# A change to a kernel

A Trainium2 kernel in raw Bass. Each change is traced through the code before it is run; then its result is given, and at the end why.

## The inputs

From the reference program:

~~~python
kernel_name = 'mk_dlrm_tower_d1_rec_r8_5b49fd'
~~~

The reference program's inputs, by name, type and shape:

~~~text
dense_ctx: float32 [512, 16]
ids: int32 [512, 32]
tbl_0: float32 [12500, 64]
tbl_1: float32 [125000, 64]
tbl_2: float32 [1000, 64]
tbl_3: float32 [12500, 64]
tbl_4: float32 [125000, 64]
tbl_5: float32 [1250, 64]
tbl_6: float32 [12500, 64]
tbl_7: float32 [1250, 64]
tbl_8: float32 [12500, 64]
tbl_9: float32 [125000, 64]
tbl_10: float32 [1250, 64]
tbl_11: float32 [1000, 64]
tbl_12: float32 [1000, 64]
tbl_13: float32 [1000, 64]
tbl_14: float32 [12500, 64]
tbl_15: float32 [1000, 64]
tbl_16: float32 [1250, 64]
tbl_17: float32 [1250, 64]
tbl_18: float32 [12500, 64]
tbl_19: float32 [1250, 64]
tbl_20: float32 [12500, 64]
tbl_21: float32 [1000, 64]
tbl_22: float32 [1250, 64]
tbl_23: float32 [1250, 64]
tbl_24: float32 [12500, 64]
tbl_25: float32 [1000, 64]
tbl_26: float32 [1000, 64]
tbl_27: float32 [1000, 64]
tbl_28: float32 [1250, 64]
tbl_29: float32 [1000, 64]
tbl_30: float32 [1000, 64]
tbl_31: float32 [1000, 64]
W_top1: float32 [272, 512]
b_top1: float32 [512]
W_top2: float32 [512, 256]
b_top2: float32 [256]
W_top3: float32 [256, 1]
L0_rec_W0: float32 [128, 1024]
L0_rec_b0: float32 [128]
L0_rec_W1: float32 [128, 2048]
L0_rec_b1: float32 [128]
L0_rec_W2: float32 [128, 2048]
L0_rec_b2: float32 [128]
~~~

## The kernel

This version passes the check below.

~~~python
from contextlib import ExitStack
import concourse.bass as bass
from concourse import mybir
FP32 = mybir.dt.float32
INT32 = mybir.dt.int32
ALU = mybir.AluOpType
ACT = mybir.ActivationFunctionType
B, NF, K = 512, 32, 64
C = 64
P = 128
Q = 32
DENSE = 16
BANK = 512
GROUPS = B // P
TILES = 8
SMP = 2 * TILES
STEPS = B // SMP
PAIRS = STEPS // 2
QUARTERS = 4
FQ = NF // QUARTERS
HF = NF // 2
D_COLS, L_COLS = 160, 128
X_AT = D_COLS + L_COLS
HALF = X_AT + HF
PROD = X_AT
BLOCKS = PROD // Q
ROW = 40
SHIFT = (0, 12, 24, 16)
SLOTS = 2 * D_COLS
A_COLS = L_COLS + HF
NS = NF + 1
W_SEQUENCE = ("w1d",) * 4 + ("x0",) + ("w0t",) * 3 + ("w1h",) * 2 + ("x1",) + ("w0z",) * 4 + ("v",) + ("x2",) \
    + ("d",) + ("w2c",) * 4 + ("x3",)
W_BANKS = sum(w[0] != "x" for w in W_SEQUENCE)
NTH = [W_SEQUENCE[:k].count(w) for k, w in enumerate(W_SEQUENCE)]
NSMALL = 9
NLATE = 6
Z0_CHUNKS = ((0, 6), (6, 11), (11, HF))
T_BY_ACT, T_BY_DVE = (0, 2, 4, 6, 7), (1, 3, 5)
NA, ND = len(T_BY_ACT), len(T_BY_DVE)
LOOKUP_PAIRS = (GROUPS - 1) * QUARTERS // 2
HALF_B = B // 2
def dlrm_tower(nc, dense_ctx, ids, tables, W_top1, b_top1, W_top2, b_top2, W_top3,
               W0, b0, W1, b1, W2, b2, y_out):
    ctx = ExitStack()
    with ctx:
        def sb(name, shape, dt=FP32):
            return ctx.enter_context(nc.sbuf_tensor(name, shape, dt))
        def ps(name, shape):
            return ctx.enter_context(nc.psum_tensor(name, shape, FP32))
        def sem(name):
            return ctx.enter_context(nc.semaphore(name))
        X_flat = sb("X", [P, B // 2 * NF])
        X_fields = X_flat[:, :].rearrange("p (t f) -> p t f", f=NF)
        X_halves = X_flat[:, :].rearrange("p (u f) -> p u f", f=HF)
        G1_all = X_flat[:, :].rearrange("p (n y s) -> p n y s", n=STEPS, s=SMP)
        prod = sb("prod", [P, 2 * SMP * HALF])
        by_tile = [prod[:, :].rearrange("p (e t v c) -> p e t v c", e=2, v=2, c=HALF)[:, e] for e in range(2)]
        by_half = [p.rearrange("p t v c -> p (t v) c") for p in by_tile]
        fields = sb("fields", [P, 2, TILES, NS])
        PT = sb("PT", [P, SMP * PROD])
        PT_blocks = PT[:, :].rearrange("p (t b r) -> p t b r", t=TILES, r=Q)
        T_flat = sb("T_sb", [P, SLOTS * SMP])
        T_slots = T_flat[:, :].rearrange("p (c s) -> p c s", s=SMP)
        G2_flat = sb("G2_sb", [P, HF * B])
        G2_sb = G2_flat[:, :].rearrange("p (y b) -> p y b", y=HF)
        G2_parts = sb("G2_parts", [P, 2, HF * SMP])
        E_q = sb("E_q", [P, FQ, K])
        H_sb = sb("H_sb", [P, 2 * BANK])
        H_T = sb("H_T", [P, TILES, C])
        W1d = sb("W1d", [P, NF, C])
        W1h = sb("W1h", [P, HF, C])
        W2c = sb("W2c", [P, HF, P])
        W0T = sb("W0T", [P, 2 * BLOCKS, C])
        W0z = sb("W0z", [P, NF, C])
        V_T = sb("V_T", [P, 4, P])
        kept = sb("kept", [P, STEPS, NS * 4])
        b1_all = sb("b1_all", [P, C])
        ident = sb("ident", [P, P])
        ids_0 = sb("ids_0", [P, NF], INT32)
        ids_g = sb("ids_g", [P, NF], INT32)
        Wt3 = sb("Wt3", [P, 2])
        dT = sb("dT", [P, B])
        b0_col = sb("b0_col", [P, 1])
        zb = sb("zb", [P, 3])
        zb64 = sb("zb64", [P, 3])
        bt1 = sb("bt1", [P, 4])
        bt2 = sb("bt2", [P, 2])
        E_0 = G2_flat[:, 0:NF * K].rearrange("p (z k) -> p z k", z=NF)
        W1_raw = G2_flat[:, 2048:4096].rearrange("p (i z) -> p i z", z=NF)
        W2_raw = G2_flat[:, 4096:6144].rearrange("p (i z) -> p i z", z=NF)
        W0_raw = G2_flat[:, 6144:7168].rearrange("p (i z) -> p i z", z=NF)
        W2_b1 = T_flat[:, 0:2048].rearrange("p (i z) -> p i z", z=NF)
        W0_sym = T_flat[0:C, 2048:2048 + 2 * PROD]
        d_raw = T_flat[:, 2624:2624 + GROUPS * DENSE].rearrange("p (g d) -> p g d", g=GROUPS)
        V_raw = T_flat[:, 2752:2752 + NF]
        Wt1 = prod[:, 0:1024].rearrange("p (a n) -> p a n", a=2)
        Wt2 = prod[:, 1024:2048].rearrange("p (a n) -> p a n", a=4)
        Wt1d = prod[:, 2048:2048 + P]
        zA = T_flat[:, 0:512]
        zB = T_flat[:, 512:1024]
        h1 = T_flat[:, 1024:3072].rearrange("p (m b) -> p m b", m=4)
        h2 = T_flat[:, 3072:4096].rearrange("p (m b) -> p m b", m=2)
        y_sb = T_flat[0:1, 4096:4608]
        z0_high = T_flat[0:C, 4608:5120]
        psT = ps("psT", [P, 4, BANK])
        psX = ps("psX", [P, 4, BANK])
        small_in, late_in = sem("small_in"), sem("late_in")
        b1_in = sem("b1_in")
        w0_in, w1_in, w2_in, d_in = sem("w0_in"), sem("w1_in"), sem("w2_in"), sem("d_in")
        d_spread = sem("d_spread")
        zeroed = sem("zeroed")
        v_products, v_raw = sem("v_products"), sem("v_raw")
        ids0_in, idsg_in = sem("ids0_in"), sem("idsg_in")
        identity = sem("identity")
        w0_sym = sem("w0_sym")
        zb_ready = sem("zb_ready")
        w_tr, w_evac = sem("w_tr"), sem("w_evac")
        first_rows = [sem(f"first_rows{q}") for q in range(QUARTERS)]
        rows_in = sem("rows_in")
        lookups_begun = sem("lookups_begun")
        x_tr = sem("x_tr")
        x_evac = [sem(f"x_evac{k}") for k in range(2)]
        px_ready, pt_ready = sem("px_ready"), sem("pt_ready")
        h_ready, h_evac, h_tr, ht_ready = sem("h_ready"), sem("h_evac"), sem("h_tr"), sem("ht_ready")
        t_ready, t_free = sem("t_ready"), sem("t_free")
        t_by_act, t_by_dve, t_stored = sem("t_by_act"), sem("t_by_dve"), sem("t_stored")
        g0_ready, g0_evac = sem("g0_ready"), sem("g0_evac")
        g1_sent = sem("g1_sent")
        turns = sem("turns")
        g2_ready, g2_copied, g2_added = sem("g2_ready"), sem("g2_copied"), sem("g2_added")
        z0_ready, z1_ready, z2_ready = sem("z0_ready"), sem("z1_ready"), sem("z2_ready")
        za_evac, zb_evac, z0_evac = sem("za_evac"), sem("zb_evac"), sem("z0_evac")
        h1_ready, h1_evac = sem("h1_ready"), sem("h1_evac")
        h2_ready, h2_evac = sem("h2_ready"), sem("h2_evac")
        y_ready, y_evac, y_sent = sem("y_ready"), sem("y_evac"), sem("y_sent")
        block = ctx.enter_context(nc.Block())
        def x_copy(copy, odd, bank, first_tile, first_field):
            rows = psX[C * odd:C * odd + C, bank, :].rearrange("p (a h s) -> p h s a", h=2, s=C)
            to = X_fields[:, bass.ds(first_tile, C), bass.ds(first_field + odd, FQ // 2, step=2)]
            for h in range(2):
                last = copy(to[C * h:C * h + C], rows[:, h])
            last.then_inc(x_evac[odd], 1)
        T_BANKS = [psT[:, 2:4], psX[:, 0:2], psX[:, 2:4], psT[:, 0:2], psT[:, 2:4], psX[:, 0:2], psT[:, 0:2], psT[:, 2:4]]
        Z0_BANKS = [psT[:, 2:4, 0:P], psX[:, 1:4:2, 0:P]]
        def t_copy(copy, t):
            return copy(T_slots[:, :, 2 * t:2 * t + 2], T_BANKS[t][:, :, 0:SLOTS].rearrange("p h c -> p c h"))
        @block.sync
        def _(sp):
            sp.dma_start(ids_0[:, :], ids[0:P, :]).then_inc(ids0_in, 16)
            sp.dma_start(W1_raw.rearrange("p i z -> p (i z)"), W1).then_inc(w1_in, 16)
            sp.dma_start(W0_raw.rearrange("p i z -> p (i z)"), W0).then_inc(w0_in, 16)
            sp.dma_start(W2_raw.rearrange("p i z -> p (i z)"), W2).then_inc(w2_in, 16)
            sp.dma_start(d_raw, dense_ctx.rearrange("(g p) d -> p g d", p=P)).then_inc(d_in, 16)
            sp.dma_start(b1_all[:, :], b1[0:C].unsqueeze(0).broadcast_to([P, C])).then_inc(b1_in, 16)
            sp.dma_start(b0_col[0:C, :], b0[0:C].unsqueeze(1)).then_inc(small_in, 16)
            for r in (slice(0, C), slice(C, P)):
                sp.dma_start(zb[r, 0:1], b0[C:P].unsqueeze(1)).then_inc(small_in, 16)
                sp.dma_start(zb[r, 1:2], b1[C:P].unsqueeze(1)).then_inc(small_in, 16)
            sp.dma_start(zb[:, 2:3], b2.unsqueeze(1)).then_inc(small_in, 16)
            sp.dma_start(Wt3[:, :], W_top3.rearrange("(a p) o -> p (a o)", p=P),
                         allow_slow_non_contiguous=True).then_inc(small_in, 16)
            sp.dma_start(bt1[:, :], b_top1.rearrange("(m p) -> p m", p=P),
                         allow_slow_non_contiguous=True).then_inc(small_in, 16)
            sp.dma_start(bt2[:, :], b_top2.rearrange("(m p) -> p m", p=P),
                         allow_slow_non_contiguous=True).then_inc(small_in, 16)
            sp.sem_inc(t_free, 1)
            sp.wait_ge(w_evac, W_BANKS)
            for m in range(1, 4):
                sp.dma_start(dT[Q * m:Q * m + DENSE, :], dT[0:DENSE, :]).then_inc(d_spread, 16)
            def keep_g1(n):
                sp.wait_ge(t_stored, n + 1)
                for v in range(2):
                    first = SMP * (D_COLS * v + L_COLS)
                    sp.dma_start(X_flat[C * v:C * v + C, bass.ds(n * (HF * SMP), HF * SMP)],
                                 T_flat[0:C, first:first + HF * SMP]).then_inc(g1_sent, 16)
                sp.wait_ge(g1_sent, 32 * (n + 1))
                sp.sem_inc(t_free, 1)
            with sp.Fori(0, STEPS - 1) as n:
                keep_g1(n)
            sp.dma_start(Wt1, W_top1[0:2 * P, :].rearrange("(a p) n -> p a n", p=P)).then_inc(late_in, 16)
            for m in range(4):
                sp.dma_start(Wt1d[Q * m:Q * m + DENSE, :],
                             W_top1[2 * P:2 * P + DENSE, P * m:P * m + P]).then_inc(late_in, 16)
            sp.dma_start(Wt2, W_top2.rearrange("(a p) n -> p a n", p=P)).then_inc(late_in, 16)
            keep_g1(STEPS - 1)
            sp.wait_ge(y_evac, 1)
            sp.dma_start(y_out.rearrange("b o -> o b"), y_sb).then_inc(y_sent, 16)
            sp.wait_ge(y_sent, 16)
        @block.gpsimd
        def _(pool):
            nc.gpsimd.memset(ident[:, :], 0.0).then_inc(identity, 1)
            pool.wait_ge(identity, 1)
            nc.gpsimd.affine_select(out=ident[:, :], in_=ident[:, :], compare_op=ALU.not_equal, fill=1.0,
                                    base=0, pattern=[[-1, P]], channel_multiplier=1).then_inc(identity, 1)
            pool.wait_ge(ids0_in, 16)
            for z in range(NF):
                nc.gpsimd.indirect_dma_start(
                    out=E_0[:, z, :], out_offset=None, in_=tables[z],
                    in_offset=bass.IndirectOffsetOnAxis(ap=ids_0[:, z:z + 1], axis=0),
                ).then_inc(first_rows[z // FQ], 16)
            def lookups(g, q):
                if q == 0:
                    pool.wait_ge(x_tr, QUARTERS * g)
                    pool.sem_inc(lookups_begun, 1)
                    pool.dma_start(ids_g[:, :], ids[bass.ds(g * P, P), :]).then_inc(idsg_in, 16)
                    pool.wait_ge(idsg_in, 16 * g)
                else:
                    pool.wait_ge(x_tr, QUARTERS * g + q)
                pool.sem_inc(lookups_begun, 1)
                for z in range(FQ * q, FQ * q + FQ):
                    nc.gpsimd.indirect_dma_start(
                        out=E_q[:, z - FQ * q, :], out_offset=None, in_=tables[z],
                        in_offset=bass.IndirectOffsetOnAxis(ap=ids_g[:, z:z + 1], axis=0),
                    ).then_inc(rows_in, 16)
            with pool.Fori(1, GROUPS) as g:
                for q in range(QUARTERS):
                    lookups(g, q)
        @block.tensor
        def _(pe):
            mm = nc.tensor.matmul
            def transposed_to(out, rows, first, eye):
                n = rows.shape[1]
                return mm(out[first:first + n], rows, eye, start=True, stop=True, tile_position=(0, first))
            def x_transposes(rows, bank):
                for a in range(FQ // 2):
                    last = nc.tensor.transpose(psX[:, bank, P * a:P * a + P],
                                               rows[:, 2 * a:2 * a + 2, :].rearrange("s f k -> s (f k)"),
                                               ident[:, :])
                last.then_inc(x_tr, 1)
            def weight_bank(what, k, bank):
                if what == "w1d":
                    for zz in range(8):
                        for part in range(2):
                            last = transposed_to(bank[:, C * zz:C * zz + C], W1_raw[:, 0:C, 8 * k + zz], C * part,
                                                 ident[:, 0:C])
                if what == "w1h":
                    for zz in range(8):
                        for part in range(2):
                            last = transposed_to(bank[:, C * zz:C * zz + C], W1_raw[:, 0:C, HF * part + 8 * k + zz],
                                                 C * part, ident[:, C:P])
                if what == "w0t":
                    for b in range(8 * k, min(8 * k + 8, 2 * BLOCKS)):
                        for q in range(4):
                            last = transposed_to(bank[:, C * (b % 8):C * (b % 8) + C],
                                                 W0_sym[:, Q * b:Q * b + Q], Q * q, ident[0:C, 0:C])
                if what == "w0z":
                    for yy in range(8):
                        for j in range(4):
                            last = transposed_to(bank[:, C * yy:C * yy + C], W0_raw[:, :, 8 * k + yy], Q * j,
                                                 ident[:, C:P])
                if what == "v":
                    for j in range(4):
                        last = transposed_to(bank[:, 0:P], V_raw, Q * j, ident[:, :])
                if what == "d":
                    for g in range(GROUPS):
                        last = nc.tensor.transpose(bank[0:DENSE, P * g:P * g + P], d_raw[:, g, :], ident[:, :])
                if what == "w2c":
                    for a in range(4):
                        for part in range(2):
                            last = transposed_to(bank[:, P * a:P * a + P], W2_raw[:, 0:C, HF * part + 4 * k + a],
                                                 C * part, ident[:, :])
                last.then_inc(w_tr, 1)
            pe.wait_ge(identity, 2)
            banks = 0
            for place, what in enumerate(W_SEQUENCE):
                if what[0] == "x":
                    q = int(what[1])
                    pe.wait_ge(first_rows[q], 16 * FQ)
                    x_transposes(E_0[:, FQ * q:FQ * q + FQ, :], q)
                    continue
                if banks >= 4:
                    pe.wait_ge(w_evac, banks - 3)
                needs, value = {"w1d": (w1_in, 16), "w1h": (w1_in, 16), "w0t": (w0_sym, 1), "w0z": (w0_in, 16),
                                "v": (v_raw, 1), "d": (d_in, 16), "w2c": (w2_in, 16)}[what]
                pe.wait_ge(needs, value)
                weight_bank(what, NTH[place], psT[:, banks % 4, :])
                banks += 1
            def h_matmuls(m):
                pe.wait_ge(pt_ready, m + 1)
                pe.sem_inc(turns, 1)
                for blk in range(BLOCKS):
                    for q in range(4):
                        r = slice(Q * q, Q * q + Q)
                        for v in range(2):
                            last = mm(psX[C * v:C * v + C, q, 0:TILES * Q], W0T[r, BLOCKS * v + blk, :],
                                      PT_blocks[r, :, BLOCKS * v + blk, :],
                                      start=(blk == 0), stop=(blk == BLOCKS - 1), tile_position=(Q * q, C * v))
                last.then_inc(h_ready, 1)
            def h_transposes(m):
                pe.wait_ge(h_evac, m + 1)
                for t in range(TILES):
                    at = P * (t % 4)
                    last = nc.tensor.transpose(psX[:, t // 4, at:at + P], H_sb[:, P * t:P * t + P], ident[:, :])
                last.then_inc(h_tr, 1)
            def g0_matmuls(m, e):
                for t in range(TILES):
                    for h in range(2):
                        x = fields[C * h:C * h + C, e, t, :]
                        j, q = t % 4, t // 4
                        last = mm(psX[Q * j:Q * j + Q, 2 + h, NS * q:NS * (q + 1)], x[:, 0:NF], x,
                                  start=True, stop=True, tile_position=(C * h, Q * j))
                last.then_inc(g0_ready, 1)
            def t_matmuls(n, e):
                for t in range(TILES):
                    if t == 2:
                        pe.wait_ge(g0_evac, n + 1)
                    if t == 3:
                        pe.wait_ge(g2_copied, n + 1)
                    if t == 4:
                        pe.wait_ge(t_by_act, NA * n + 1)
                    if t in (5, 6):
                        pe.wait_ge(t_by_dve, ND * n + t - 4)
                    if t == 7:
                        pe.wait_ge(t_by_act, NA * n + 3)
                    pe.sem_inc(turns, 1)
                    for h in range(2):
                        r = slice(C * h, C * h + C)
                        weights = H_T[r, t, :]
                        out = T_BANKS[t][:, h, 0:SLOTS]
                        mm(out[0:C].rearrange("p (v c) -> p v c", v=2)[:, :, 0:A_COLS], weights,
                           by_tile[e][r, t, :, D_COLS:D_COLS + A_COLS], start=True, stop=True,
                           tile_position=(C * h, 0))
                        last = mm(out[C:P], weights, by_tile[e][r, t, :, 0:D_COLS], start=True, stop=True,
                                  tile_position=(C * h, C))
                    last.then_inc(t_ready, 1)
            def g2_matmuls(n, first, last_k):
                if first == 0:
                    pe.wait_ge(t_by_act, NA * (n + 1))
                    pe.wait_ge(t_by_dve, ND * (n + 1))
                    pe.sem_inc(t_stored, 1)
                low, high = slice(0, C), slice(C, P)
                cross = T_slots[low, :, :].rearrange("p (v c) s -> p v c s", v=2)[:, :, 0:L_COLS, :]
                for k in range(first, last_k):
                    start, stop = k == 0, k == HF - 1
                    mm(psT[low, 0, 0:HF * SMP], W1d[low, HF + k, :],
                       cross.rearrange("p v (z y) s -> p v z y s", y=HF)[:, :, :, k, :],
                       start=start, stop=stop, tile_position=(0, 0))
                    row = D_COLS * (k // 8) + HF * (k % 8)
                    mm(psT[high, 0, 0:HF * SMP], W1d[low, k, :], T_flat[low, SMP * row:SMP * (row + HF)],
                       start=start, stop=stop, tile_position=(0, C))
                    a, i = k // 4, k % 4
                    for v in range(2):
                        out = psT[C * v:C * v + C, 1, 0:HF * SMP]
                        row = D_COLS * v + ROW * i + SHIFT[a]
                        last = mm(out[:, SMP * 4 * a:], W1d[high, HF * v + k, :],
                                  T_flat[high, SMP * (row + 4 * a):SMP * (row + HF)],
                                  start=start, stop=stop and not a, tile_position=(C, C * v), skip_group_check=True)
                    if a:
                        for v in range(2):
                            out = psT[C * v:C * v + C, 1, 0:HF * SMP]
                            at = D_COLS * v + k
                            rows = T_flat[high, SMP * D_COLS * v:SMP * D_COLS * (v + 1)]\
                                .rearrange("p (i w s) -> p i w s", i=4, s=SMP)
                            if a == 1:
                                moving = rows[:, :, k, :]
                            else:
                                moving = rows[:, :, k:k + SHIFT[1] * (a - 1) + 1:SHIFT[1], :]\
                                    .rearrange("p i b s -> p b i s")
                            last = mm(out[:, 0:SMP * 4 * a], W1d[high, HF * v + k, :], moving,
                                      start=False, stop=stop, tile_position=(C, C * v), skip_group_check=True)
                if last_k == HF:
                    last.then_inc(g2_ready, 1)
            def tower_in_turn(n):
                turn = pe.snap(n % 2)
                with pe.If(turn < 1):
                    g0_matmuls(n, 0)
                    t_matmuls(n, 0)
                with pe.Else():
                    g0_matmuls(n, 1)
                    t_matmuls(n, 1)
            def step(n, lookups):
                pe.wait_ge(t_by_dve, ND * (n + 1))
                h_matmuls(n + 1)
                g2_matmuls(n, 0, 4)
                h_transposes(n + 1)
                if lookups:
                    pe.wait_ge(rows_in, 16 * FQ * (n + 1))
                    x_transposes(E_q, 3)
                g2_matmuls(n, 4, HF)
                if lookups:
                    for evac in x_evac:
                        pe.wait_ge(evac, QUARTERS + n + 1)
                pe.wait_ge(px_ready, n + 2)
                pe.wait_ge(ht_ready, n + 2)
                tower_in_turn(n + 1)
            pe.wait_ge(w_evac, W_BANKS)
            for evac in x_evac:
                pe.wait_ge(evac, QUARTERS)
            h_matmuls(0)
            h_transposes(0)
            pe.wait_ge(px_ready, 1)
            pe.wait_ge(ht_ready, 1)
            g0_matmuls(0, 0)
            t_matmuls(0, 0)
            with pe.Fori(0, 2 * LOOKUP_PAIRS) as n:
                step(n, True)
            with pe.Fori(2 * LOOKUP_PAIRS, STEPS - 1) as n:
                step(n, False)
            pe.wait_ge(t_by_dve, ND * STEPS)
            pe.wait_ge(g2_added, 2 + STEPS // 2)
            def z2(half):
                bank = psX[:, 0, 0:HALF_B]
                for y in range(HF):
                    mm(bank, W2c[:, y, :], G2_sb[:, y, HALF_B * half:HALF_B * (half + 1)], start=(y == 0), stop=False)
                n0 = STEPS // 2 * half
                for j in range(4):
                    last = mm(bank.rearrange("p (n q j h) -> p n q j h", q=2, j=4, h=2)[:, :, :, j, :],
                              V_T[:, j, :],
                              kept[:, n0:n0 + STEPS // 2, 4 * NF:4 * NS].rearrange("p n (q h) -> p n q h", h=2),
                              start=False, stop=(j == 3))
                last.then_inc(z2_ready, 1)
            def z0(chunk):
                for y in range(*Z0_CHUNKS[chunk]):
                    for j in range(4):
                        r = slice(Q * j, Q * j + Q)
                        for v in range(2):
                            c = 4 * (HF * v + y)
                            last = mm(Z0_BANKS[j // 2][C * v:C * v + C, j % 2].rearrange("p (n c) -> p n c", c=4),
                                      W0z[r, HF * v + y, :], kept[r, :, c:c + 4],
                                      start=(y == 0), stop=(y == HF - 1), tile_position=(Q * j, C * v))
                return last
            z2(0)
            pe.wait_ge(t_by_act, NA * STEPS)
            z0(0)
            g2_matmuls(STEPS - 1, 0, HF)
            z0(1)
            pe.wait_ge(g1_sent, 32 * STEPS)
            for y in range(HF):
                for half in range(2):
                    n0 = STEPS // 2 * half
                    last = mm(psX[C * half:C * half + C, 2, 0:HALF_B].rearrange("p (n s) -> p n s", s=SMP),
                              W1h[:, y, :], G1_all[:, n0:n0 + STEPS // 2, y, :],
                              start=(y == 0), stop=(y == HF - 1), tile_position=(0, C * half))
            last.then_inc(z1_ready, 1)
            z0(2).then_inc(z0_ready, 1)
            pe.wait_ge(g2_added, 2 + STEPS)
            pe.wait_ge(zb_evac, 1)
            z2(1)
            pe.wait_ge(late_in, 16 * NLATE)
            pe.wait_ge(d_spread, 16 * 3)
            pe.wait_ge(za_evac, 4)
            pe.wait_ge(g2_copied, STEPS + 1)
            for m in range(4):
                r = slice(Q * m, Q * m + DENSE)
                mm(psT[:, m, :], Wt1d[r, :], dT[r, :], start=True, stop=False, tile_position=(Q * m, 0))
            for m in range(4):
                mm(psT[:, m, :], Wt1[:, 0, P * m:P * m + P], zA, start=False, stop=False)
            pe.wait_ge(zb_evac, 2)
            for m in range(4):
                cols = slice(P * m, P * m + P)
                mm(psT[:, m, :], Wt1[:, 1, cols], zB, start=False, stop=True).then_inc(h1_ready, 1)
            for a in range(4):
                pe.wait_ge(h1_evac, a + 1)
                for m in range(2):
                    last = mm(psX[:, m, :], Wt2[:, a, P * m:P * m + P], h1[:, a, :],
                              start=(a == 0), stop=(a == 3))
                    if a == 3:
                        last.then_inc(h2_ready, 1)
            for a in range(2):
                pe.wait_ge(h2_evac, a + 1)
                last = mm(psX[0:1, 2, :], Wt3[:, a:a + 1], h2[:, a, :], start=(a == 0), stop=(a == 1))
            last.then_inc(y_ready, 1)
        @block.scalar
        def _(act):
            copy = nc.scalar.copy
            def weight_copy(what, k, bank):
                if what == "w1d":
                    last = copy(W1d[:, 8 * k:8 * k + 8, :], bank.rearrange("p (z o) -> p z o", o=C))
                if what == "w1h":
                    last = copy(W1h[:, 8 * k:8 * k + 8, :], bank.rearrange("p (z o) -> p z o", o=C))
                if what == "w0t":
                    n = min(8, 2 * BLOCKS - 8 * k)
                    last = copy(W0T[:, 8 * k:8 * k + n, :], bank[:, 0:C * n].rearrange("p (z o) -> p z o", o=C))
                if what == "w0z":
                    last = copy(W0z[:, 8 * k:8 * k + 8, :], bank.rearrange("p (z o) -> p z o", o=C))
                if what == "v":
                    act.wait_ge(zeroed, 1)
                    for j in range(4):
                        r = slice(Q * j, Q * j + Q)
                        last = copy(V_T[r, j, :], bank[r, 0:P])
                if what == "d":
                    for g in range(GROUPS):
                        cols = slice(P * g, P * g + P)
                        last = copy(dT[0:DENSE, cols].rearrange("d (n t h) -> d h n t", h=2, t=TILES),
                                    bank[0:DENSE, cols].rearrange("d (h n t) -> d h n t", h=2, t=TILES))
                if what == "w2c":
                    last = copy(W2c[:, 4 * k:4 * k + 4, :], bank.rearrange("p (y o) -> p y o", o=P))
                last.then_inc(w_evac, 1)
            banks = 0
            for place, what in enumerate(W_SEQUENCE):
                if what[0] == "x":
                    q = int(what[1])
                    act.wait_ge(x_tr, q + 1)
                    x_copy(copy, 1, q, 0, FQ * q)
                    continue
                act.wait_ge(w_tr, banks + 1)
                weight_copy(what, NTH[place], psT[:, banks % 4, :])
                banks += 1
            act.wait_ge(small_in, 16 * NSMALL)
            act.sem_inc(g2_copied, 1)
            def h_copy(m):
                act.wait_ge(h_ready, m + 1)
                nc.scalar.activation(H_sb[:, :].rearrange("p (t q r) -> p q t r", t=TILES, r=Q),
                                     psX[:, :, 0:TILES * Q].rearrange("p q (t r) -> p q t r", r=Q), ACT.Identity,
                                     bias=b0_col[:, :]).then_inc(h_evac, 1)
            def g0_copy(m):
                act.wait_ge(g0_ready, m + 1)
                copy(kept[:, bass.ds(m, 1), :].rearrange("p n (c q h) -> p (n h) q c", q=2, h=2),
                     psX[:, 2:4, 0:2 * NS].rearrange("p h (q c) -> p h q c", q=2)).then_inc(g0_evac, 1)
            def t_copies(n):
                act.wait_ge(t_free, n + 1)
                for t in T_BY_ACT:
                    act.wait_ge(t_ready, TILES * n + t + 1)
                    t_copy(copy, t).then_inc(t_by_act, 1)
            def g2_copy(n):
                act.wait_ge(g2_ready, n + 1)
                act.wait_ge(g2_added, n + 2)
                copy(G2_parts[:, :, :], psT[:, 0:2, 0:HF * SMP]).then_inc(g2_copied, 1)
            def step(n, lookups):
                h_copy(n + 1)
                if lookups:
                    first_tile = act.snap((n // QUARTERS) * C + C)
                    first_field = act.snap((n % QUARTERS) * FQ)
                    act.wait_ge(x_tr, QUARTERS + n + 1)
                    for odd in range(2):
                        x_copy(copy, odd, 3, first_tile, first_field)
                g2_copy(n)
                g0_copy(n + 1)
                t_copies(n + 1)
            h_copy(0)
            g0_copy(0)
            t_copies(0)
            with act.Fori(0, 2 * LOOKUP_PAIRS) as n:
                step(n, True)
            with act.Fori(2 * LOOKUP_PAIRS, STEPS - 1) as n:
                step(n, False)
            act.wait_ge(zb_ready, 1)
            act.wait_ge(z2_ready, 1)
            act.wait_ge(g2_ready, STEPS)
            act.wait_ge(g1_sent, 32 * STEPS)
            g2_copy(STEPS - 1)
            def zb_copy(half):
                nc.scalar.activation(zB[:, HALF_B * half:HALF_B * (half + 1)], psX[:, 0, 0:HALF_B], ACT.Identity,
                                     bias=zb64[:, 2:3]).then_inc(zb_evac, 1)
            zb_copy(0)
            act.wait_ge(z1_ready, 1)
            for half in range(2):
                r = slice(C * half, C * half + C)
                nc.scalar.activation(zA[C:P, HALF_B * half:HALF_B * (half + 1)], psX[r, 2, 0:HALF_B], ACT.Identity,
                                     bias=zb64[r, 1:2]).then_inc(za_evac, 1)
            act.wait_ge(z0_ready, 1)
            for i in range(2):
                nc.scalar.activation(z0_high[:, 2 * P * i:2 * P * (i + 1)].rearrange("p (j c) -> p j c", j=2),
                                     Z0_BANKS[i][C:P], ACT.Identity, bias=zb64[C:P, 0:1]).then_inc(z0_evac, 1)
            act.wait_ge(z2_ready, 2)
            zb_copy(1)
            for m in range(4):
                act.wait_ge(h1_ready, m + 1)
                nc.scalar.activation(h1[:, m, :], psT[:, m, :], ACT.Relu, bias=bt1[:, m:m + 1]).then_inc(h1_evac, 1)
            for m in range(2):
                act.wait_ge(h2_ready, m + 1)
                nc.scalar.activation(h2[:, m, :], psX[:, m, :], ACT.Relu, bias=bt2[:, m:m + 1]).then_inc(h2_evac, 1)
            act.wait_ge(y_ready, 1)
            copy(y_sb.rearrange("o (g h u) -> o g h u", g=GROUPS, h=2),
                 psX[0:1, 2, :].rearrange("o (g u h) -> o g h u", g=GROUPS, h=2)).then_inc(y_evac, 1)
        @block.vector
        def _(dve):
            tt = nc.vector.tensor_tensor
            cp = nc.vector.tensor_copy
            nc.vector.memset(b0_col[C:P, :], 0.0)
            nc.vector.memset(V_T[:, :, :], 0.0).then_inc(zeroed, 1)
            nc.vector.memset(fields[:, :, :, NF:NS], 1.0)
            dve.wait_ge(w0_in, 16)
            w0 = W0_raw[0:C, :, :]
            def sym(out, z0, nz, y0, ny):
                return tt(out, w0[:, z0:z0 + nz, y0:y0 + ny],
                          w0[:, y0:y0 + ny, z0:z0 + nz].rearrange("p y z -> p z y"), ALU.add)
            for v in range(2):
                squares = W0_sym[:, PROD * v:PROD * v + D_COLS].rearrange("p (i w) -> p i w", w=ROW)
                for a in range(4):
                    z0 = HF * v + 4 * a
                    at = SHIFT[a] + 4 * a
                    cp(squares[:, :, at:at + 4], w0[:, z0:z0 + 4, z0:z0 + 4])
                    if a < 3:
                        sym(squares[:, :, at + 4:SHIFT[a] + HF], z0, 4, z0 + 4, HF - 4 * a - 4)
                last = sym(W0_sym[:, PROD * v + D_COLS:PROD * (v + 1)].rearrange("p (z y) -> p z y", y=HF),
                           8 * v, 8, HF, HF)
            last.then_inc(w0_sym, 1)
            dve.wait_ge(w2_in, 16)
            dve.wait_ge(b1_in, 16)
            tt(W2_b1, W2_raw, b1_all[:, :].unsqueeze(2).broadcast_to([P, C, NF]), ALU.mult).then_inc(v_products, 1)
            dve.wait_ge(v_products, 1)
            nc.vector.tensor_reduce(V_raw, W2_b1.rearrange("p i z -> p z i"), mybir.AxisListType.X, ALU.add)\
                .then_inc(v_raw, 1)
            dve.wait_ge(small_in, 16 * NSMALL)
            nc.vector.tensor_scalar_mul(zb64[:, :], zb[:, :], float(K)).then_inc(zb_ready, 1)
            def times(out, x, z0, nz, y0, ny):
                shape = [P, x.shape[1], nz, ny]
                return tt(out, x[:, :, z0:z0 + nz].unsqueeze(3).broadcast_to(shape),
                          x[:, :, y0:y0 + ny].unsqueeze(2).broadcast_to(shape), ALU.mult)
            def cross(e, first_tile, v, y0, ny):
                x = X_fields[:, bass.ds(first_tile, TILES), :]
                out = by_tile[e][:, :, v, D_COLS:X_AT].rearrange("p t (z y) -> p t z y", y=HF)
                return times(out[:, :, :, y0:y0 + ny], x, 8 * v, 8, HF + y0, ny)
            def square(e, a, x, out, y0, ny):
                rows = out.rearrange("p u (i w) -> p u i w", w=ROW)
                return times(rows[:, :, :, SHIFT[a] + y0:SHIFT[a] + y0 + ny], x, 4 * a, 4, y0, ny)
            def x_of(e, first_tile):
                cp(fields[:, e, :, 0:NF], X_fields[:, bass.ds(first_tile, TILES), :])
                return cp(by_half[e][:, :, X_AT:HALF], X_halves[:, bass.ds(2 * first_tile, SMP), :])
            def products(e, first_tile):
                x = X_halves[:, bass.ds(2 * first_tile, SMP), :]
                for a in range(4):
                    square(e, a, x, by_half[e][:, :, 0:D_COLS], 4 * a, HF - 4 * a)
                for v in range(2):
                    cross(e, first_tile, v, 0, HF)
                x_of(e, first_tile).then_inc(px_ready, 1)
            def ht_sum(m):
                dve.wait_ge(h_tr, m + 1)
                nc.vector.tensor_reduce(H_T[:, :, :], psX[:, 0:2, :].rearrange("p b (t v o) -> p (b t) o v", v=2, o=C),
                                        mybir.AxisListType.X, ALU.add).then_inc(ht_ready, 1)
            def t_copies(n):
                dve.wait_ge(t_free, n + 1)
                for t in T_BY_DVE:
                    dve.wait_ge(t_ready, TILES * n + t + 1)
                    t_copy(cp, t).then_inc(t_by_dve, 1)
            def transposes(e):
                return nc.vector.transpose(PT[:, :].rearrange("p (u c) -> p u c", c=PROD),
                                           by_half[e][:, :, 0:PROD])
            for q in range(QUARTERS):
                dve.wait_ge(x_tr, q + 1)
                x_copy(cp, 0, q, 0, FQ * q)
                for evac in x_evac:
                    dve.wait_ge(evac, q + 1)
                v = q // 2
                x = X_fields[:, 0:TILES, HF * v:HF * v + HF]
                out = by_tile[0][:, :, v, 0:D_COLS]
                for a in range(4):
                    y0, y1 = max(4 * a, 8 * (q % 2)), 8 * (q % 2) + 8
                    if y0 < y1:
                        square(0, a, x, out, y0, y1 - y0)
                if v:
                    for u in range(2):
                        cross(0, 0, u, 8 * (q % 2), 8)
            x_of(0, 0).then_inc(px_ready, 1)
            dve.wait_ge(px_ready, 1)
            transposes(0).then_inc(pt_ready, 1)
            dve.sem_inc(g2_added, 2)
            products(1, TILES)
            ht_sum(0)
            dve.wait_ge(px_ready, 2)
            dve.wait_ge(h_ready, 1)
            transposes(1).then_inc(pt_ready, 1)
            def add(n):
                dve.wait_ge(g2_copied, n + 2)
                part = G2_parts[:, :, :].rearrange("p k (y s) -> p k y s", s=SMP)
                tt(G2_sb[:, :, bass.ds(n * SMP, SMP)], part[:, 0], part[:, 1], ALU.add).then_inc(g2_added, 1)
            def step(n, e, quarters):
                t_copies(n)
                if quarters is not None:
                    for evac in x_evac:
                        dve.wait_ge(evac, quarters)
                dve.wait_ge(t_ready, TILES * (n + 1))
                products(e, dve.snap((n + 2) * TILES))
                ht_sum(n + 1)
                dve.wait_ge(px_ready, n + 3)
                dve.wait_ge(h_ready, n + 2)
                transposes(e).then_inc(pt_ready, 1)
                add(n)
            with dve.Fori(0, LOOKUP_PAIRS) as r:
                for e in range(2):
                    step(2 * r + e, e, dve.snap(((r + 1) // QUARTERS) * QUARTERS + QUARTERS))
            for evac in x_evac:
                dve.wait_ge(evac, QUARTERS * GROUPS)
            with dve.Fori(LOOKUP_PAIRS, PAIRS - 1) as r:
                for e in range(2):
                    step(2 * r + e, e, None)
            t_copies(STEPS - 2)
            ht_sum(STEPS - 1)
            add(STEPS - 2)
            t_copies(STEPS - 1)
            add(STEPS - 1)
            dve.wait_ge(z0_ready, 1)
            for i in range(2):
                dve.wait_ge(z0_evac, i + 1)
                tt(zA[0:C, :].rearrange("p (u j h) -> p j u h", j=4, h=2)[:, 2 * i:2 * i + 2],
                   Z0_BANKS[i][0:C].rearrange("p j (u h) -> p j u h", h=2),
                   z0_high.rearrange("p (j u h) -> p j u h", j=4, h=2)[:, 2 * i:2 * i + 2],
                   ALU.add).then_inc(za_evac, 1)
_TABLES = [f"tbl_{f}" for f in range(NF)]
_INS = ["dense_ctx", "ids", *_TABLES, "W_top1", "b_top1", "W_top2", "b_top2", "W_top3",
        "L0_rec_W0", "L0_rec_b0", "L0_rec_W1", "L0_rec_b1", "L0_rec_W2", "L0_rec_b2"]
def kernel(**inputs):
    import numpy as _np
    import concourse.bacc as _bacc
    from concourse import mybir as _mybir
    from concourse.bass_utils import run_bass_kernel_spmd as _run
    nc = _bacc.Bacc("TRN2", target_bir_lowering=False, num_devices=1)
    arrays, aps = {}, {}
    for name in _INS:
        a = _np.ascontiguousarray(inputs[name])
        arrays[f"in_{name}"] = a
        aps[name] = nc.dram_tensor(f"in_{name}", a.shape, _mybir.dt.from_np(a.dtype), kind="ExternalInput").ap()
    y = nc.dram_tensor("y", [B, 1], _mybir.dt.float32, kind="ExternalOutput").ap()
    dlrm_tower(nc, aps["dense_ctx"], aps["ids"], [aps[t] for t in _TABLES],
               aps["W_top1"], aps["b_top1"], aps["W_top2"], aps["b_top2"], aps["W_top3"],
               aps["L0_rec_W0"], aps["L0_rec_b0"], aps["L0_rec_W1"], aps["L0_rec_b1"],
               aps["L0_rec_W2"], aps["L0_rec_b2"], y)
    r = _run(nc, [arrays], core_ids=[0])
    return r.results[0]["y"]
~~~

## The check

Each version is built for the chip and then run in the instruction-level simulator with its race detector on. The run must end, and the outputs must be finite and agree with the reference within bounds. A version can fail by a data race, a semaphore race, a deadlock, NaN or inf, wrong values, a read of memory that it has not written, or a refusal by the build. The simulator fills memory that was never written with NaN and refuses most reads of bytes that still belong to an earlier tile.

## Change 1, to the kernel above

~~~diff
--- before.py
+++ after.py
@@ -28,7 +28,10 @@
 SHIFT = (0, 12, 24, 16)
 SLOTS = 2 * D_COLS
 A_COLS = L_COLS + HF
-NS = NF + 1
+NS = NF + 2
+GRAM = 2 * NF + 2
+G0_AT = 352
+ONES = (0, NF + 1)
 W_SEQUENCE = ("w1d",) * 4 + ("x0",) + ("w0t",) * 3 + ("w1h",) * 2 + ("x1",) + ("w0z",) * 4 + ("v",) + ("x2",) \
     + ("d",) + ("w2c",) * 4 + ("x3",)
 W_BANKS = sum(w[0] != "x" for w in W_SEQUENCE)
@@ -57,7 +60,7 @@
         prod = sb("prod", [P, 2 * SMP * HALF])
         by_tile = [prod[:, :].rearrange("p (e t v c) -> p e t v c", e=2, v=2, c=HALF)[:, e] for e in range(2)]
         by_half = [p.rearrange("p t v c -> p (t v) c") for p in by_tile]
-        fields = sb("fields", [P, 2, TILES, NS])
+        fields = sb("fields", [P, 2, TILES // 2, GRAM])
         PT = sb("PT", [P, SMP * PROD])
         PT_blocks = PT[:, :].rearrange("p (t b r) -> p t b r", t=TILES, r=Q)
         T_flat = sb("T_sb", [P, SLOTS * SMP])
@@ -294,17 +297,18 @@
                     last = nc.tensor.transpose(psX[:, t // 4, at:at + P], H_sb[:, P * t:P * t + P], ident[:, :])
                 last.then_inc(h_tr, 1)
             def g0_matmuls(m, e):
-                for t in range(TILES):
+                pe.wait_ge(g0_evac, m + 1)
+                pe.sem_inc(turns, 1)
+                for pair in range(TILES // 2):
+                    q, g = pair // 2, pair % 2
+                    at = G0_AT + GRAM * q
                     for h in range(2):
-                        x = fields[C * h:C * h + C, e, t, :]
-                        j, q = t % 4, t // 4
-                        last = mm(psX[Q * j:Q * j + Q, 2 + h, NS * q:NS * (q + 1)], x[:, 0:NF], x,
-                                  start=True, stop=True, tile_position=(C * h, Q * j))
+                        x = fields[C * h:C * h + C, e, pair, :]
+                        last = mm(psX[C * g:C * g + C, 2 + h, at:at + GRAM], x[:, 1:1 + 2 * NF], x,
+                                  start=True, stop=True, tile_position=(C * h, C * g))
                 last.then_inc(g0_ready, 1)
             def t_matmuls(n, e):
                 for t in range(TILES):
-                    if t == 2:
-                        pe.wait_ge(g0_evac, n + 1)
                     if t == 3:
                         pe.wait_ge(g2_copied, n + 1)
                     if t == 4:
@@ -375,6 +379,7 @@
                 g2_matmuls(n, 0, 4)
                 h_transposes(n + 1)
                 if lookups:
+                    pe.wait_ge(g0_evac, n + 2)
                     pe.wait_ge(rows_in, 16 * FQ * (n + 1))
                     x_transposes(E_q, 3)
                 g2_matmuls(n, 4, HF)
@@ -391,6 +396,7 @@
             h_transposes(0)
             pe.wait_ge(px_ready, 1)
             pe.wait_ge(ht_ready, 1)
+            pe.sem_inc(g0_evac, 1)
             g0_matmuls(0, 0)
             t_matmuls(0, 0)
             with pe.Fori(0, 2 * LOOKUP_PAIRS) as n:
@@ -407,7 +413,8 @@
                 for j in range(4):
                     last = mm(bank.rearrange("p (n q j h) -> p n q j h", q=2, j=4, h=2)[:, :, :, j, :],
                               V_T[:, j, :],
-                              kept[:, n0:n0 + STEPS // 2, 4 * NF:4 * NS].rearrange("p n (q h) -> p n q h", h=2),
+                              kept[:, n0:n0 + STEPS // 2, 4 * ONES[j % 2]:4 * ONES[j % 2] + 4]
+                              .rearrange("p n (q h) -> p n q h", h=2),
                               start=False, stop=(j == 3))
                 last.then_inc(z2_ready, 1)
             def z0(chunk):
@@ -415,11 +422,12 @@
                     for j in range(4):
                         r = slice(Q * j, Q * j + Q)
                         for v in range(2):
-                            c = 4 * (HF * v + y)
+                            c = 4 * (1 + HF * v + y)
                             last = mm(Z0_BANKS[j // 2][C * v:C * v + C, j % 2].rearrange("p (n c) -> p n c", c=4),
                                       W0z[r, HF * v + y, :], kept[r, :, c:c + 4],
                                       start=(y == 0), stop=(y == HF - 1), tile_position=(Q * j, C * v))
                 return last
+            pe.wait_ge(g0_evac, STEPS + 1)
             z2(0)
             pe.wait_ge(t_by_act, NA * STEPS)
             z0(0)
@@ -506,8 +514,12 @@
                                      bias=b0_col[:, :]).then_inc(h_evac, 1)
             def g0_copy(m):
                 act.wait_ge(g0_ready, m + 1)
-                copy(kept[:, bass.ds(m, 1), :].rearrange("p n (c q h) -> p (n h) q c", q=2, h=2),
-                     psX[:, 2:4, 0:2 * NS].rearrange("p h (q c) -> p h q c", q=2)).then_inc(g0_evac, 1)
+                for j in range(4):
+                    r, i = slice(Q * j, Q * j + Q), j % 2
+                    last = copy(kept[r, bass.ds(m, 1), 4 * i:4 * (i + NF + 1)].rearrange("p n (c q h) -> p (n h) q c", q=2, h=2),
+                                psX[r, 2:4, G0_AT:G0_AT + 2 * GRAM].rearrange("p h (q c) -> p h q c", q=2)
+                                [:, :, :, (NF + 1) * i:(NF + 1) * (i + 1)])
+                last.then_inc(g0_evac, 1)
             def t_copies(n):
                 act.wait_ge(t_free, n + 1)
                 for t in T_BY_ACT:
@@ -526,11 +538,11 @@
                     for odd in range(2):
                         x_copy(copy, odd, 3, first_tile, first_field)
                 g2_copy(n)
+                t_copies(n + 1)
                 g0_copy(n + 1)
-                t_copies(n + 1)
             h_copy(0)
+            t_copies(0)
             g0_copy(0)
-            t_copies(0)
             with act.Fori(0, 2 * LOOKUP_PAIRS) as n:
                 step(n, True)
             with act.Fori(2 * LOOKUP_PAIRS, STEPS - 1) as n:
@@ -569,8 +581,10 @@
             tt = nc.vector.tensor_tensor
             cp = nc.vector.tensor_copy
             nc.vector.memset(b0_col[C:P, :], 0.0)
+            for c in ONES:
+                nc.vector.memset(kept[:, :, 4 * c:4 * c + 4], 0.0)
             nc.vector.memset(V_T[:, :, :], 0.0).then_inc(zeroed, 1)
-            nc.vector.memset(fields[:, :, :, NF:NS], 1.0)
+            nc.vector.memset(fields[:, :, :, 0:GRAM:GRAM - 1], 1.0)
             dve.wait_ge(w0_in, 16)
             w0 = W0_raw[0:C, :, :]
             def sym(out, z0, nz, y0, ny):
@@ -607,7 +621,8 @@
                 rows = out.rearrange("p u (i w) -> p u i w", w=ROW)
                 return times(rows[:, :, :, SHIFT[a] + y0:SHIFT[a] + y0 + ny], x, 4 * a, 4, y0, ny)
             def x_of(e, first_tile):
-                cp(fields[:, e, :, 0:NF], X_fields[:, bass.ds(first_tile, TILES), :])
+                cp(fields[:, e, :, 1:1 + 2 * NF],
+                   X_fields[:, bass.ds(first_tile, TILES), :].rearrange("p (pair i) f -> p pair (i f)", i=2))
                 return cp(by_half[e][:, :, X_AT:HALF], X_halves[:, bass.ds(2 * first_tile, SMP), :])
             def products(e, first_tile):
                 x = X_halves[:, bass.ds(2 * first_tile, SMP), :]
~~~

### Trace

**1. The diff, hunk by hunk.**
- Constants: `NS` 33 → 34. `GRAM` = 66, `G0_AT` = 352, `ONES` = (0, 33).
- `fields` becomes [P, 2, 4, 66].
- `g0_matmuls` works on pairs of tiles and writes `psX` banks 2 and 3, columns 352:484. It starts with a wait on `g0_evac` and an increment of `turns`.
- `t_matmuls` loses the `t == 2` wait on `g0_evac`.
- PE `step`: `g0_evac >= n+2` before `x_transposes`, only with lookups.
- PE prologue: `pe.sem_inc(g0_evac, 1)`.
- `z2` and `z0` take new columns of `kept`, after `g0_evac >= STEPS+1`.
- `g0_copy` becomes four quadrant copies and moves behind `t_copies`.
- DVE: memsets of `kept` slots 0 and 33, of the ones columns in `fields`, and a new `x_of` layout.

**2. Space.** `fields` stays 2\*4\*66\*4 = 2112 bytes. `kept` grows to 32\*136\*4 = 17408.
- Large tensors: X 32768, prod 38912, PT 18432, T 20480, G2 32768, making 143360.
- G2_parts 2048, E_q 2048, H_sb 4096, H_T 2048, fields 2112: 155712.
- W1d 8192, W1h 4096, W2c 8192, W0T 4608, W0z 8192, V_T 2048: 191040.
- kept 17408, b1_all 256, ident 512, both ids 256, dT 2048: 211520. The small ones add about 60 bytes, some 200 if padded.

224 − 16 KiB leaves about 212,800 bytes, so it fits with about 1.2 KB left.

**3. Does the Gram layout keep the values?** Pair = 2q+g holds tiles 4q+2g and 4q+2g+1. The stationary `x[:, 1:65]` puts tile i at partitions 64g+32i, which is quadrant j = 2g+i. That matches tile 4q+j of the old code. Moving columns 0:33 are ones then tile 0; 33:66 are tile 1 then ones. For even j the copy takes source 0:33 to slots 0:33. For odd j it takes 33:66 to slots 1:34. Field y therefore sits in slot 1+y in both cases, and `c = 4 * (1 + HF * v + y)` reads it. The sums sit in slot 0 or 33, as `ONES[j % 2]` says.

**4. Does `z2` read unwritten bytes?** It reads all 128 partitions of slot 0 or 33, while only half the quadrants receive sums. The others come from `memset(kept[:, :, 4 * c:4 * c + 4], 0.0)`, and `V_T` is zero there. The memset stands ahead of the one that raises `zeroed` in DVE's FIFO, and ACT waits for `zeroed` in the "v" weight copy before any `g0_copy`. Both reads are covered.

**5. `fields` reuse.** `x_of` for step n+2 writes half e after `dve.wait_ge(t_ready, TILES * (n + 1))`. The PE issues `g0_matmuls(n)` before those matmuls, and matmuls complete in program order. Columns 0 and 65 are outside `1:1 + 2 * NF`, so the ones persist. The slice 0:66:65 names exactly two columns.

**6. Operand legality.** The new matmul has K = 64, M = 64, N = 66 at tile (64h, 64g), with output start 64g; columns end at 484, inside the 512-column bank. Bank 2+h always gets row tile h, as `t_matmuls` at t=2 does, so no two row tiles meet there. ACT reads PSUM fp32 and writes SBUF.

**7. Semaphore counts.** The PE increment gives 1, so `g0_matmuls(0)` passes. ACT's first increment needs `g0_ready` 1, which follows it. Trip m waits for m+1, meaning copy m−1. The final wait is 33 = 1 + 32 copies. Could the early increment meet a wait meant for another? ACT's next increment always hangs on the matmuls behind the wait, so the values are forced.

**8. Deadlock?** With lookups at trip n, the PE wants `g0_evac >= n+2`, meaning copy n. ACT runs copy n after `t_copies(n)`, which needs only `t_ready` up to 8n+8 and `t_free`; both come from earlier work. ACT then does `h_copy(n+1)`, which the PE has already awaited. No cycle appears.

**9. The removed wait and the bytes.** T at t=2 writes `psX` banks 2 and 3, columns 0:320; the Gram lies at 352:484. `start=True` clears bits but no data, and each Gram is one matmul. `h_matmuls` uses columns 0:256. `x_transposes` fills bank 3 whole and is guarded by the new wait. Byte ranges are therefore kept apart or ordered.

**10. Are the banks kept apart too?** Formerly `g0_evac >= n+1` at t=2 put copy n before every later PE write to banks 2 and 3. Now the order on ACT is `t_copies(n)` then `g0_copy(n)`. Take n = 0. The PE enters `step(0)`:
- `pe.wait_ge(t_by_dve, ND * (n + 1))`: 3, the copies of t = 1, 3, 5.
- `h_matmuls(1)`: `pt_ready >= 2`. DVE raised it after `h_ready >= 1` and `px_ready >= 2`, neither of which involves `g0_copy(0)`.
- Then `mm(psX[C * v:C * v + C, q, 0:TILES * Q], ...)` writes banks 2 and 3 on all quadrants for q = 2, 3.

ACT still copies t = 6 and 7, then reads `psX[r, 2:4, G0_AT:...]`. Nothing from `g0_evac` 2 stands before these matmuls. The new wait in `step` is behind `h_matmuls`, and without lookups it is absent.

**11. Could another chain order them?** `h_evac >= 2` does follow copy 0 on ACT, but it guards `h_transposes(1)`, after the writes. `t_by_act` values waited for inside `t_matmuls(0)` reach only 3. `g2_matmuls` waits for 5, which is still before `g0_copy` on ACT and after `h_matmuls`. No chain exists. At a middle trip such as n = 12 the picture is identical, and at n = 30, the last loop trip, `h_matmuls(31)` faces `g0_copy(30)` the same way.

**12. Does it matter with disjoint columns?** The Trainium skill's PSUM page states that a TensorE write and a ScalarE read on one bank × quadrant collide even at disjoint columns, and that guarding must be by bank, not address. The overlap is also long: 72 matmuls of 256 columns against copies that begin two ACT T copies later.

**13. The tail.** `g0_evac >= STEPS+1` precedes `z2` and `z0`, so copy 31 is finished before banks 1, 3 and 2 are reused. This place is clean.

**14. Weighing.** Layout, counts, space and initialization hold. The one fault is the unordered pair PE `h_matmuls(n+1)` and ACT `g0_copy(n)` in `psX` banks 2 and 3, met first at n = 0 and on every later trip. The bytes are disjoint, so a detector that looks only at addresses would let it through. A check that counts bank conflicts should report it. The forecast is a PSUM bank conflict.

Verdict before the run: it fails with a data race (chance of passing: 30 in 100).

### Result

The version failed with a data race.

~~~text
PsumBankConflict: PSUM bank conflict (core 0): Activation READ(psX) and the earlier PE WRITE(psX) both use PSUM bank 6, partitions 0-31, and nothing orders them: the earlier instruction is PE instruction #485 and engine Activation is only synchronized with PE instructions through #472.
Prior Instruction I-911 :  PE Matmult out=[dt.float32@psX_set+1024:[[2048, 64], [1, 256]]] in=[dt.float32@PT_set+294944:[[4608, 32], [576, 8], [1, 32]], dt.float32@W0T_set+73792:[[1152, 32], [1, 64]]] start_tensor_calc=False stop_tensor_calc=False tile_size=(32, 64) tile_position=(64, 0) 
Current Instruction I-1951 : ACT TensorCopy wait:S[g0_ready]>=1 out=[dt.float32@kept_set:[[4352, 32], [1, 2], [2, 2], [4, 33]]] in=[dt.float32@psX_set+1376:[[2048, 32], [512, 2], [66, 2], [1, 33]]] 
~~~

## Trying a fix

Step 10. psX_set+1024 and +1376 are both psX's bank 2, reported as bank 6; tile_position=(64, 0) is `h_matmuls` at q=2, v=0. `g0_evac >= n+2` must precede `h_matmuls(n + 1)` on every trip, so the misplaced lookup-only wait moves up.

~~~diff
--- before.py
+++ after.py
@@ -376,9 +376,9 @@
             def step(n, lookups):
                 pe.wait_ge(t_by_dve, ND * (n + 1))
+                pe.wait_ge(g0_evac, n + 2)
                 h_matmuls(n + 1)
                 g2_matmuls(n, 0, 4)
                 h_transposes(n + 1)
                 if lookups:
-                    pe.wait_ge(g0_evac, n + 2)
                     pe.wait_ge(rows_in, 16 * FQ * (n + 1))
                     x_transposes(E_q, 3)
~~~

The PE's own increment plus copies 0 to n make n+2, so the wait orders every Gram read before the next H write and still covers `x_transposes`. ACT reaches copy n after `t_copies(n)`, which needs only T matmuls already issued and an earlier store, so no cycle forms. `h_matmuls(0)` needs no wait. The remaining risk is a fault hidden by the first one, in the new layout of `kept` or the tail. Chance of passing: 88 in 100.

The patched version passed the check.

The run confirms the wait on `g0_evac` ahead of `h_matmuls(n + 1)`; the patched version was not run on a chip. The patch cures the fault; the t == 2 wait stays removed and `g0_copy` stays behind `t_copies`. It gives up overlap of the H matmuls with `t_copies(n)` and `g0_copy(n)`, although only q = 2 and 3 conflict. It leaves the wait in `g0_matmuls` ordering nothing further.

## Why change 1 failed

The rule is that of the Trainium skill's PSUM page: TensorE writes and ScalarE reads are kept apart by bank × quadrant, not by column. Before the change, `g0_copy` ran ahead of `t_copies`, and the t == 2 wait put it before every later PE write to `psX` banks 2 and 3. A chip would be harmed if the two overlap: the page reports error 1004 and wrong reads even at disjoint columns.

The trace in hindsight. The forecast was right, and by the real cause. Steps 10 to 12 decided it: no chain orders `g0_copy(0)` before `h_matmuls(1)`, and the bank rule ignores columns.

Step 6 is false in "Bank 2+h always gets row tile h": `h_matmuls` writes bank 2 from the row tile at 64, and bank 3 from the one at 96. Step 12's "72 matmuls of 256 columns" counts all four banks; 9 blocks × 2 banks × 2 halves gives 36 into banks 2 and 3.

The result settles step 14's doubt, since the detector does report bank conflicts at disjoint columns. The failing run shows no trip beyond the first pair; the patched version ran through every trip with the wait in place.

To carry over. When a change moves a PSUM result to free columns of a bank and drops or delays the wait on its evacuation, check every later access by another engine to that bank and quadrant, a TensorE write above all, for a chain from the evacuating read, whatever columns it touches.
